# A change to a kernel

A Trainium2 kernel in Tile for eight cores. Each change is traced through the code before it is run; then its result is given, and at the end why.

## The inputs

From the reference program:

~~~python
kernel_name = 'mk_decoder_postln_d1_seqx_r2_f0848a'
~~~

The reference program's inputs, by name, type and shape, before any split over the cores:

~~~text
x: bfloat16 [16, 256, 2048]
ctx_4096: bfloat16 [16, 256, 2048]
L0_attn_bv_q: bfloat16 [4, 512]
L0_attn_bv_k: bfloat16 [4, 512]
L0_attn_bv_v: bfloat16 [4, 512]
L0_xattn_Wq: bfloat16 [512, 256]
L0_xattn_Wk: bfloat16 [512, 256]
L0_xattn_Wv: bfloat16 [512, 256]
L0_xattn_Wo: bfloat16 [256, 512]
L0_xattn_bo: bfloat16 [256]
L0_xattn_g: bfloat16 [1, 256, 1]
L0_ffn_router_w: bfloat16 [4, 2048]
L0_ffn_A: bfloat16 [4, 16, 2048]
L0_ffn_B: bfloat16 [4, 2048, 16]
~~~

## The kernel

This version passes the check below. Parts that the changes do not touch are left out, as marked.

~~~python
import random
from concourse import mybir, bass
from concourse.masks import make_identity
from concourse.libnrt import PhysicalAddress, get_dma_mask_from_physical, logical_to_physical_core_id
BF = mybir.dt.bfloat16
F32 = mybir.dt.float32
A = mybir.AluOpType
AF = mybir.ActivationFunctionType
AX = mybir.AxisListType
ET = mybir.EngineType
NB = 2
T = 256
D = 2048
H = 4
EPS = 1e-5
BANKS = 8
def input_shard_spec():
    c8 = ("core_a", "core_b", "hbm")
    return {"x": (c8, None, None), "ctx_4096": (c8, None, None)}
def _phys(logical):
    return logical_to_physical_core_id(logical, 0, trn_type="TRN2")
class Obj:
    def __init__(self, plan, name, alloc=None, slot=None, t=None):
        self.name, self.alloc, self.t = name, alloc, t
        self.writer, self.readers, self.touch = {}, {}, set()
        self.base = set()
        self.psum = False
        if slot is not None:
            prev = plan.slots.get(slot)
            if prev is not None:
                self.prev = prev
                self.base = prev.touch
            plan.slots[slot] = self
class Plan:
    def __init__(self):
        self.ops, self.slots = [], {}
    def op(self, forms, r=(), w=(), alloc=(), after=(), lat=0.0):
        i = len(self.ops)
        deps = set(after)
        def norm(x):
            return x if isinstance(x, tuple) else (x, None)
        for x in r:
            o, p = norm(x)
            for k in (list(o.writer) if p is None else [p, None]):
                if k in o.writer:
                    deps.add(o.writer[k])
            deps |= o.base
            o.readers.setdefault(p, set()).add(i)
            o.touch.add(i)
        for x in w:
            o, p = norm(x)
            deps |= o.base
            for k in (set(o.writer) | set(o.readers) if p is None else {p, None}):
                if k in o.writer:
                    deps.add(o.writer[k])
                deps |= o.readers.get(k, set())
            if p is None:
                o.writer, o.readers = {None: i}, {}
            else:
                o.writer[p] = i
                o.readers[p] = set()
            o.touch.add(i)
        deps.discard(i)
        self.ops.append(dict(i=i, forms=forms, deps=deps, alloc=list(alloc), lat=lat, objs=[norm(x)[0] for x in list(r) + list(w)]))
        return i
# ... lines 66 to 99 left out
        def arm(i):
            est[i] = []
            for f in ops[i]["forms"]:
                rt = 0.0
                for d in ops[i]["deps"]:
                    t = done[d] + (0.12 if eng_of[d] == f[0] else 0.2)
                    if t > rt:
                        rt = t
                est[i].append((rt, f))
# ... lines 109 to 166 left out
        return dict(finish=max(done), order=order, start=start, done=done, eng=eng_of, where=where)
# ... lines 168 to 214 left out
        self.finish = best["finish"]
        return best["order"]
def kernel(tc, ins, outs):
    nc = tc.nc
    V, S, G, PE, SP = nc.vector, nc.scalar, nc.gpsimd, nc.tensor, nc.sync
    x, ctx, out = ins["x"], ins["ctx_4096"], outs[0]
    rsd = [nc.dram_tensor(f"rsd{k}", [8, 1024], BF) for k in range(2)]
    rx = [nc.dram_tensor(f"rx{k}", [7, 128, D], BF) for k in range(4)]
    with (
        tc.tile_pool(name="const", bufs=1) as cp,
        tc.tile_pool(name="main", bufs=1) as up,
        tc.tile_pool(name="psum", bufs=1, space=bass.MemoryType.PSUM) as pp,
        tc.collective(replica_groups=[list(range(8))], shared_outs=[r[:] for r in rx], sems=4) as cc,
    ):
        plan = Plan()
        op = plan.op
        def sb(name, shape, dtype=BF, slot=None):
            tag = slot or name
            return Obj(plan, name, lambda: up.tile(list(shape), dtype, name=name, tag=tag, bufs=1), slot)
        def ps(name, n=512, dtype=F32):
            o = Obj(plan, name)
            o.psum = True
            o.alloc = lambda: pp.tile([128, n], dtype, name=name, tag=f"bank{o.bank}", bufs=1)
            return o
        def psb(name):
            return ps(name, 1024, BF)
        def have(t, name):
            return Obj(plan, name, t=t)
        def pe(cost, fn, **k):
            return op([("PE", cost, fn)], **k)
        def dve(cost, fn, **k):
            return op([("DVE", cost, fn)], **k)
        def act(cost, fn, **k):
            return op([("ACT", cost, fn)], **k)
        def pool(cost, fn, **k):
            return op([("POOL", cost, fn)], **k)
        def evac(ca, cd, fn, **k):
            return op([("ACT", ca, lambda: fn(S.copy)), ("DVE", cd, lambda: fn(V.tensor_copy))], **k)
        def load(cost, fn, w):
            return op([("LOAD", cost, fn)], w=w, lat=2.9)
# ... lines 255 to 261 left out
        def v4(o, lo, a):
            return o.t[:, lo:lo + 1024].rearrange("p (a c) -> p a c", a=a)
        def wk_raw(): return v4(raw0, 0, 4)
        def wq_raw(): return v4(raw0, 1024, 4)
        def wo_raw(): return v4(raw0, 2048, 2)
        def wv(): return v4(raw0, 3072, 4)
        def ld_in(o, src, i):
            return lambda: SP.dma_start(out=o.t[:, :, i * 1024:i * 1024 + 1024],
                                        in_=src.rearrange("(a p) d -> p a d", p=128)[:, :, i * 1024:i * 1024 + 1024])
        def ld_bv():
            for i, nm in enumerate(("q", "k", "v")):
                S.dma_start(out=bvr.t[16 * i:16 * i + 16, :],
                            in_=ins[f"L0_attn_bv_{nm}"].rearrange("h (a p) -> (h a) p", p=128))
        def ld_w(dst, nm):
            return lambda: SP.dma_start(out=dst(), in_=ins[nm].rearrange("(a p) c -> p a c", p=128))
        def ld_small():
            with nc.allow_non_contiguous_dma(reason="two 256-element vectors"):
                SP.dma_start(out=bog.t[:, 0, :], in_=ins["L0_xattn_bo"].rearrange("(a p) -> p a", p=128))
                SP.dma_start(out=bog.t[:, 1, :], in_=ins["L0_xattn_g"].rearrange("o (a p) u -> p (o a u)", p=128))
        def ld_a():
            SP.dma_start(out=raw1.t[0:64, 0:D], in_=ins["L0_ffn_A"].rearrange("e r f -> (e r) f"))
            SP.dma_start(out=raw1.t[64:68, 0:D], in_=ins["L0_ffn_router_w"][:, :])
        def ld_b():
            SP.dma_start(out=raw1.t[:, D:D + 1024].rearrange("p (e l r) -> p e l r", e=4, l=16),
                         in_=ins["L0_ffn_B"].rearrange("e (p l) r -> p e l r", l=16))
# ... lines 287 to 306 left out
        ident = cp.tile([128, 128], BF, name="ident")
        ones = cp.tile([128, 128], BF, name="ones")
        mask = cp.tile([128, 384], BF, name="mask")
        blk = cp.tile([128, 2], BF, name="blk")
        mhalf = cp.tile([128, 1], F32, name="mhalf")
        ind = cp.tile([128, 8, 128], BF, name="ind")
        rsb = [cp.tile([128, 4, 32], BF, name=f"rsb{i}") for i in range(2)]
        tri = cp.tile([128, 4, 4], F32, name="tri")
        def constants():
# ... lines 316 to 330 left out
            e1 = cp.tile([128, 16], BF, name="e1")
            V.tensor_add(e1[:], ident[:, 0:16], ident[:, 32:48])
            e2 = cp.tile([128, 16], BF, name="e2")
# ... lines 334 to 339 left out
        def warmup():
            for i in range(36):
                PE.matmul(warm.t[:], lhsT=ones[:], rhs=ones[:], start=True, stop=True)
# ... lines 343 to 350 left out
        def f_bsg():
            V.tensor_scalar(bsg.t[:], bvT.t[:], 0.0, 2.0, A.is_ge, A.mult)
            V.tensor_scalar(bsg.t[:], bsg.t[:], -1.0, None, A.add)
            V.tensor_mul(wsg.t[:], bsg.t[:, 0:16], bsg.t[:, 16:32])
        dve(0.5, f_bsg, r=[bvT], w=[bsg, wsg])
        pe(0.06, lambda: PE.matmul(tal.t[:], lhsT=ones[:], rhs=babs.t[:], start=True, stop=True), r=[babs], w=[tal], alloc=[tal])
        def f_al():
            V.reduce_sum(alpha.t[:], tal.t[:].rearrange("p (g a) -> p g a", a=4), axis=AX.X)
            V.scalar_tensor_tensor(ch.t[:], alpha.t[:, 0:4], 2.0 * (512 ** -0.5) / (512.0 * 512.0), alpha.t[:, 4:8], A.mult, A.mult)
            V.tensor_scalar(av.t[:], alpha.t[:, 8:12], 0.5 / 512.0, None, A.mult)
        dve(0.5, f_al, r=[tal], w=[alpha, ch, av])
        def f_sgn():
            V.tensor_scalar(sgn.t[:], sgn.t[:], 0.0, 2.0, A.is_ge, A.mult)
            V.tensor_scalar(sgn.t[:], sgn.t[:], -1.0, None, A.add)
        dve(1.3, f_sgn, r=[sgn], w=[sgn])
        wkT = sb("wkT", (128, 2, 512)); wqT = sb("wqT", (128, 2, 512)); woT = sb("woT", (128, 4, 256))
        def wtr(name, dst, srcs, part):
            p = psb(name)
            def tr():
                for i, s_ in enumerate(srcs()):
                    PE.transpose(p.t[:, i * 128:i * 128 + 128], s_, ident[:])
            pe(0.54, tr, r=[(raw0, part)], w=[p], alloc=[p])
            evac(0.95, 0.62, lambda cpy: cpy(dst.t[:].rearrange("p a b -> p (a b)"), p.t[:]), r=[p], w=[dst])
        pT = sb("pT", (128, 2, 8, 256))
        def load_wk():
            wtr("t_wk", wkT, lambda: [wk_raw()[:, o, c * 128:c * 128 + 128] for c in range(2) for o in range(4)], "wk")
        def load_wq():
            wtr("t_wq", wqT, lambda: [wq_raw()[:, o, c * 128:c * 128 + 128] for c in range(2) for o in range(4)], "wq")
        def load_p():
            wtr("t_wo", woT, lambda: [wo_raw()[:, o, a * 128:a * 128 + 128] for a in range(4) for o in range(2)], "wo")
            for hp in range(4):
                q2 = [ps(f"pp{hp}{i}") for i in range(2)]
                def mm(hp=hp, q2=q2):
                    for ct in range(2):
                        for i in range(2):
                            PE.matmul(q2[i].t[:, ct * 256:ct * 256 + 256], lhsT=wv()[64 * i:64 * i + 64, hp, ct * 128:ct * 128 + 128],
                                      rhs=woT.t[64 * i:64 * i + 64, hp, :], start=True, stop=True, tile_position=(64 * i, 0))
                pe(0.4, mm, r=[(raw0, "wv"), woT], w=q2, alloc=q2)
                for i in range(2):
                    evac(0.5, 0.65, lambda cpy, hp=hp, i=i, q2=q2: cpy(pT.t[:, :, 2 * hp + i, :], q2[i].t[:].rearrange("p (c o) -> p c o", c=2)),
                         r=[q2[i]], w=[(pT, 2 * hp + i)])
        aT = sb("aT", (128, 16, 68)); bT = sb("bT", (64, D))
        def b_lm(): return raw1.t[:, D + 1024:2 * D].rearrange("p (l e r) -> p l e r", l=16, e=4)
        def load_ffn():
            for half in range(2):
                p = psb(f"t_a{half}")
                def tr(half=half, p=p):
                    for i in range(8):
                        f = half * 8 + i
                        PE.transpose(p.t[:, i * 68:(i + 1) * 68], raw1.t[0:68, f * 128:f * 128 + 128], ident[0:68, 0:68])
                pe(0.4, tr, r=[(raw1, "a")], w=[p], alloc=[p])
                evac(0.55, 0.38, lambda cpy, half=half, p=p: cpy(aT.t[:, half * 8:half * 8 + 8, :].rearrange("p a b -> p (a b)"), p.t[:, 0:544]),
                     r=[p], w=[(aT, half)])
            pool(1.0, lambda: G.tensor_copy(b_lm().rearrange("p l e r -> p e l r"), raw1.t[:, D:D + 1024].rearrange("p (e l r) -> p e l r", e=4, l=16)),
                 r=[(raw1, "b")], w=[(raw1, "lm")])
            for half in range(2):
                p = psb(f"t_b{half}")
                def tr(half=half, p=p):
                    for i in range(8):
                        PE.transpose(p.t[0:64, i * 128:i * 128 + 128], b_lm()[:, half * 8 + i].rearrange("p e r -> p (e r)"), ident[:])
                pe(0.54, tr, r=[(raw1, "lm")], w=[p], alloc=[p])
                dve(1.15, lambda half=half, p=p: V.tensor_copy(bT.t[:].rearrange("k (p l) -> k l p", l=16)[:, half * 8:half * 8 + 8, :],
                                                               p.t[0:64, :].rearrange("k (l p) -> k l p", p=128)),
                    r=[p], w=[(bT, half)])
        bo = sb("bo", (128, 2), F32); g16 = sb("g16", (128, 2), F32)
        def f_bog():
            V.tensor_copy(bo.t[:], bog.t[:, 0, :])
            V.tensor_scalar(g16.t[:], bog.t[:, 1, :], 16.0, None, A.mult)
        dve(0.2, f_bog, r=[bog], w=[bo, g16])
        junk = sb("junk", (128, 512))
        class Norm:
            def __init__(self, name, pre, key):
                self.name, self.pre, self.key = name, pre, key
                self.sums = sb(name + "_s", (128, 4), F32)
                self.ssq = sb(name + "_q", (128, 4), F32)
            def square(self, i):
                act(0.58, lambda: S.activation(junk.t[:], self.pre()[:, i * 512:i * 512 + 512], AF.Square, accum_out=self.ssq.t[:, i:i + 1]),
                    r=[self.key(i)], w=[(self.ssq, i), (junk, self.name + str(i))])
            def finish(self, extra_w=()):
                st = sb(self.name + "_st", (128, 5), F32)
                scr = sb(self.name + "_scr", (128, 8), F32)
                def a():
                    V.tensor_scalar(scr.t[:, 0:4], self.sums.t[:], -1.0 / D, 0.0, A.mult, A.add, accum_out=st.t[:, 0:1])
                    V.tensor_scalar(st.t[:, 1:2], st.t[:, 0:1], -1.0, None, A.mult)
                dve(0.3, a, r=[self.sums], w=[(scr, 0), (st, 0)])
                def b():
                    V.tensor_scalar(scr.t[:, 4:8], self.ssq.t[:], 1.0 / D, 0.0, A.mult, A.add, accum_out=st.t[:, 2:3])
                    V.scalar_tensor_tensor(st.t[:, 3:4], st.t[:, 0:1], st.t[:, 1:2], st.t[:, 2:3], A.mult, A.add)
                    V.tensor_scalar(st.t[:, 3:4], st.t[:, 3:4], 0.0, EPS, A.max, A.add)
                dve(0.55, b, r=[self.ssq, (st, 0)], w=[(scr, 1), (st, 1)])
                pool(0.55, lambda: G.tensor_tensor(st.t[:, 4:5], st.t[:, 3:4], mhalf[:, 0:1], A.pow), r=[(st, 1)], w=[(st, 2)])
                for i in range(2):
                    def ap(e, i=i):
                        sl = self.pre()[:, i * 1024:i * 1024 + 1024]
                        e.tensor_scalar(sl, sl, st.t[:, 0:1], st.t[:, 4:5], A.add, A.mult)
                    ks = [self.key(2 * i), self.key(2 * i + 1)]
                    op([("DVE", 0.46, lambda ap=ap: ap(V)), ("POOL", 1.25, lambda ap=ap: ap(G))], r=ks + [(st, 0), (st, 2)], w=ks)
        tanhs = []
        def attn(b):
            xb = xs[b]
            xT = sb(f"xT{b}", (128, 16, 256), slot="xT")
            xw = sb(f"xw{b}", (128, 16, 256), slot="xw")
            v = sb(f"v{b}", (128, 2, D), slot="v")
            at = sb(f"at{b}", (128, 4, 384), slot="at")
            for g in range(4):
                p = psb(f"t_x{b}{g}")
                def tr(g=g, p=p):
                    for i in range(4):
                        for tt in range(2):
                            PE.transpose(p.t[:, (i * 2 + tt) * 128:(i * 2 + tt) * 128 + 128],
                                         xb.t[:, tt, (g * 4 + i) * 128:(g * 4 + i) * 128 + 128], ident[:])
                pe(0.54, tr, r=[(xb, g // 2)], w=[p], alloc=[p])
                evac(0.95, 0.62, lambda cpy, g=g, p=p: cpy(xT.t[:, g * 4:g * 4 + 4, :].rearrange("p a b -> p (a b)"), p.t[:]), r=[p], w=[(xT, g)])
                def sg(g=g):
                    for i in range(4):
                        db = g * 4 + i
                        V.tensor_scalar(xw.t[:, db, :], xT.t[:, db, :], wsg.t[:, db:db + 1], None, A.mult)
                dve(0.8, sg, r=[(xT, g), wsg], w=[(xw, g)])
            for tt in range(2):
                for hf in range(2):
                    def vm(e, tt=tt, hf=hf):
                        sl = slice(hf * 1024, hf * 1024 + 1024)
                        e.tensor_tensor(v.t[:, tt, sl], xb.t[:, tt, sl], sgn.t[:, sl], A.mult)
                    op([("DVE", 0.6, lambda vm=vm: vm(V)), ("POOL", 2.15, lambda vm=vm: vm(G))], r=[(xb, hf), sgn], w=[(v, (tt, hf))])
            for h in range(H):
                sc = ps(f"sc{b}{h}", 384)
                def mm(h=h, sc=sc):
                    for st in range(2):
                        for k in range(4):
                            db = h * 4 + k
                            PE.matmul(sc.t[:, 256 * st:256 * st + (256 if st == 0 else 128)],
                                      lhsT=xw.t[:, db, st * 128:st * 128 + 128], rhs=xT.t[:, db, st * 128:256],
                                      start=(k == 0), stop=(k == 3))
                pe(0.82, mm, r=[(xT, h), (xw, h)], w=[sc], alloc=[sc])
                th = sb(f"th{b}{h}", (128, 384), slot=f"th{h % 2}")
                def tanh(h=h, sc=sc, th=th):
                    S.activation(th.t[:], sc.t[:], AF.Tanh, scale=ch.t[:, h:h + 1])
                tanhs.append(act(0.45, tanh, r=[sc, ch], w=[th]))
                dve(0.48, lambda h=h, th=th: V.scalar_tensor_tensor(at.t[:, h, :], th.t[:], 1.0, mask[:], A.add, A.mult), r=[th], w=[(at, h)])
            x1 = sb(f"x1_{b}", (128, 2, D))
            for tt in range(2):
                ln = Norm(f"ln1_{b}{tt}", lambda tt=tt: x1.t[:, tt], lambda i, tt=tt: (x1, (tt, i)))
                for h in range(H):
                    p = ps(f"av{b}{tt}{h}")
                    def mm(tt=tt, h=h, p=p):
                        for st in range(tt + 1):
                            c0 = 0 if tt == 0 else (128 if st == 0 else 256)
                            PE.matmul(p.t[:], lhsT=at.t[:, h, c0:c0 + 128], rhs=v.t[:, st, h * 512:h * 512 + 512], start=(st == 0), stop=(st == tt))
                    pe(0.27 * (tt + 1), mm, r=[(at, h)] + [(v, (st, h // 2)) for st in range(tt + 1)], w=[p], alloc=[p])
                    def ad(tt=tt, h=h, p=p, ln=ln):
                        sl = slice(h * 512, h * 512 + 512)
                        V.scalar_tensor_tensor(x1.t[:, tt, sl], p.t[:], av.t[:, h:h + 1], xb.t[:, tt, sl], A.mult, A.add,
                                               accum_out=ln.sums.t[:, h:h + 1])
                    dve(0.66, ad, r=[p, av, (xb, h // 2)], w=[(x1, (tt, h)), (ln.sums, h)])
                    ln.square(h)
                ln.finish()
            return x1
        def ctx_path(b):
            c = cs[b]
            cT = sb(f"cT{b}", (128, 16, 256), slot="cT")
            ek = [sb(f"ek{b}{i}", (128, 8, 512), slot=f"ek{i}") for i in range(2)]
            gacc = [ps(f"gacc{b}{i}") for i in range(2)]
            for g in range(4):
                p = psb(f"t_c{b}{g}")
                def tr(g=g, p=p):
                    for i in range(4):
                        for ct in range(2):
                            PE.transpose(p.t[:, (i * 2 + ct) * 128:(i * 2 + ct) * 128 + 128],
                                         c.t[:, ct, (g * 4 + i) * 128:(g * 4 + i) * 128 + 128], ident[:])
                pe(0.54, tr, r=[(c, g // 2)], w=[p], alloc=[p])
                evac(0.95, 0.62, lambda cpy, g=g, p=p: cpy(cT.t[:, g * 4:g * 4 + 4, :].rearrange("p a b -> p (a b)"), p.t[:]), r=[p], w=[(cT, g)])
                for i in range(4):
                    nt = g * 4 + i
                    p = ps(f"k{b}{nt}")
                    def mm(nt=nt, p=p):
                        for ct in range(2):
                            PE.matmul(p.t[:], lhsT=c.t[:, ct, nt * 128:nt * 128 + 128], rhs=wkT.t[:, ct, :], start=(ct == 0), stop=(ct == 1))
                    pe(0.54, mm, r=[(c, g // 2), wkT], w=[p], alloc=[p])
                    act(0.48, lambda nt=nt, p=p: S.activation(ek[nt // 8].t[:, nt % 8, :], p.t[:], AF.Exp), r=[p], w=[(ek[nt // 8], nt)])
                    def gm(nt=nt):
                        for ct in range(2):
                            PE.matmul(gacc[ct].t[:], lhsT=cT.t[:, nt, ct * 128:ct * 128 + 128], rhs=ek[nt // 8].t[:, nt % 8, :],
                                      start=(nt == 0), stop=(nt == 15))
                    pe(0.54, gm, r=[(cT, g), (ek[nt // 8], nt)], w=gacc, alloc=gacc if nt == 0 else ())
            zp = ps(f"z{b}", 4)
            def z():
                for ot in range(4):
                    for nt in range(16):
                        PE.matmul(zp.t[:, ot:ot + 1], lhsT=ek[nt // 8].t[:, nt % 8, ot * 128:ot * 128 + 128],
                                  rhs=ones[:, 0:1], start=(nt == 0), stop=(nt == 15))
            pe(1.7, z, r=ek, w=[zp], alloc=[zp])
            rz = sb(f"rz{b}", (128, 4), F32)
            dve(0.1, lambda: V.reciprocal(rz.t[:], zp.t[:]), r=[zp], w=[rz])
            gT = sb(f"gT{b}", (128, 2, 512), slot="gT")
            for ct in range(2):
                evac(0.5, 0.63, lambda cpy, ct=ct: cpy(gT.t[:, ct, :], gacc[ct].t[:]), r=[gacc[ct]], w=[(gT, ct)])
            mT = sb(f"mT{b}", (128, 4, 256))
            for ot in range(4):
                mp = ps(f"m{b}{ot}", 256)
                def mm(ot=ot, mp=mp):
                    for i in range(2):
                        h = 2 * ot + i
                        for ct in range(2):
                            PE.matmul(mp.t[64 * i:64 * i + 64, :], lhsT=gT.t[:, ct, h * 64:h * 64 + 64], rhs=pT.t[:, ct, h, :],
                                      start=(ct == 0), stop=(ct == 1), tile_position=(0, 64 * i))
                pe(0.35, mm, r=[gT, (pT, 2 * ot), (pT, 2 * ot + 1)], w=[mp], alloc=[mp])
                dve(0.4, lambda ot=ot, mp=mp: V.tensor_scalar(mT.t[:, ot, :], mp.t[:], rz.t[:, ot:ot + 1], 0.125, A.mult, A.mult), r=[mp, rz], w=[(mT, ot)])
            return mT
        def q_path(b, x1):
            sl = ("eqA", "eqB") if b == 0 else ("xT", "xw")
            eq = [sb(f"eq{b}{i}", (128, 2, D), slot=sl[i]) for i in range(2)]
            stp = ps(f"st{b}", 128)
            def stv(): return stp.t[:].rearrange("p (m h n) -> p m h n", m=2, h=8)
            for np_ in range(2):
                for i in range(2):
                    c = np_ * 2 + i
                    for ot in range(4):
                        p = ps(f"q{b}{c}{ot}")
                        def mm(c=c, ot=ot, p=p):
                            for ct in range(2):
                                PE.matmul(p.t[:], lhsT=wqT.t[:, ct, ot * 128:ot * 128 + 128], rhs=x1.t[:, ct, c * 512:c * 512 + 512],
                                          start=(ct == 0), stop=(ct == 1))
                        pe(0.54, mm, r=[wqT, (x1, (0, c)), (x1, (1, c))], w=[p], alloc=[p])
                        act(0.48, lambda c=c, ot=ot, p=p: S.activation(eq[ot // 2].t[:, ot % 2, c * 512:c * 512 + 512], p.t[:], AF.Exp),
                            r=[p], w=[(eq[ot // 2], (ot, 2 * c)), (eq[ot // 2], (ot, 2 * c + 1))])
                    def st(np_=np_, i=i):
                        for n2 in range(4):
                            nt = i * 4 + n2
                            n0 = np_ * 1024 + nt * 128
                            for ot in range(4):
                                PE.matmul(stv()[:, np_, 2 * ot:2 * ot + 2, nt], lhsT=eq[ot // 2].t[:, ot % 2, n0:n0 + 128], rhs=blk[:], start=True, stop=True)
                    pe(0.48, st, r=[(eq[ot // 2], (ot, 2 * c + u)) for ot in range(4) for u in range(2)], w=[(stp, c)],
                       alloc=[stp] if c == 0 else ())
                tr_ = psb(f"t_rs{b}{np_}")
                if b == 1:
                    r = have(rsb[np_], f"rsb{np_}")
                    def rc(np_=np_, r=r):
                        with nc.allow_low_precision(reason="softmax reciprocals as a bf16 matmul operand"):
                            V.reciprocal(r.t[:, :, 0:16].rearrange("p j (h i) -> p j h i", i=2),
                                         stp.t[:, np_ * 64:np_ * 64 + 64].rearrange("p (h j i) -> p j h i", h=8, j=4))
                    dve(0.48, rc, r=[(stp, 2 * np_), (stp, 2 * np_ + 1)], w=[r])
                    pe(0.1, lambda r=r, p=tr_: PE.transpose(p.t[:, 0:128], r.t[:].rearrange("p j k -> p (j k)"), ident[:]), r=[r], w=[tr_], alloc=[tr_])
                    rT = sb(f"rT{b}{np_}", (128, 128))
                    dve(0.14, lambda rT=rT, p=tr_: V.tensor_copy(rT.t[:], p.t[:, 0:128]), r=[tr_], w=[rT])
                    for j in range(4):
                        for otp in range(2):
                            rb = ps(f"rb{b}{np_}{otp}{j}")
                            def mm(otp=otp, j=j, rb=rb, rT=rT):
                                for o2 in range(2):
                                    for i in range(2):
                                        c0 = o2 * 256 + i * 128
                                        PE.matmul(rb.t[:, c0:c0 + 128], lhsT=ind[32 * j:32 * j + 32, (otp * 2 + o2) * 2 + i, :],
                                                  rhs=rT.t[32 * j:32 * j + 32, :], start=True, stop=True, tile_position=(32 * j, 0))
                            pe(0.31, mm, r=[rT], w=[rb], alloc=[rb])
                            def ml(np_=np_, otp=otp, j=j, rb=rb):
                                n0 = np_ * 1024 + j * 256
                                e = eq[otp].t[:, :, n0:n0 + 256]
                                V.tensor_mul(e, e, rb.t[:].rearrange("p (o n) -> p o n", o=2))
# ... lines 609 to 612 left out
                def rc(np_=np_, rs=rs):
                    with nc.allow_low_precision(reason="softmax reciprocals as a bf16 factor"):
                        V.reciprocal(rs.t[:], stp.t[:, np_ * 64:np_ * 64 + 64])
                dve(0.48, rc, r=[(stp, 2 * np_), (stp, 2 * np_ + 1)], w=[rs])
                pe(0.1, lambda rs=rs, p=tr_: PE.transpose(p.t[0:64, 0:128], rs.t[:], ident[:]), r=[rs], w=[tr_], alloc=[tr_])
                rT = sb(f"rT{b}{np_}", (64, 128))
                dve(0.14, lambda rT=rT, p=tr_: V.tensor_copy(rT.t[:], p.t[0:64, 0:128]), r=[tr_], w=[rT])
                rb = sb(f"rb{b}{np_}", (128, 4, 1024), slot="rb")
                d = rsd[np_]
                def wr(d=d, rT=rT):
                    SP.dma_start(out=d[:, :].rearrange("h (n p) -> (h n) p", p=128), in_=rT.t[:])
                def rd(d=d, rb=rb):
                    for h2 in range(2):
                        SP.dma_start(out=rb.t[64 * h2:64 * h2 + 64],
                                     in_=d[:, :].rearrange("(o t) n -> t o n", t=2)[h2].partition_broadcast(64))
# ... lines 628 to 630 left out
                for otp in range(2):
                    def ml(np_=np_, otp=otp, rb=rb):
                        e = eq[otp].t[:, :, np_ * 1024:np_ * 1024 + 1024]
                        V.tensor_mul(e, e, rb.t[:, 2 * otp:2 * otp + 2, :])
                    ks = [(eq[otp], (otp * 2 + o2, np_ * 4 + j)) for o2 in range(2) for j in range(4)]
                    dve(1.15, ml, r=[rb] + ks, w=ks)
            return eq
        def xout(b, x1, qn, mT):
            t = sb(f"t{b}", (128, 2, D), slot=f"xin{b}")
            sq = sb(f"sq{b}", (128, 2, D), slot=f"cin{b}")
            ln = [Norm(f"ln2_{b}{o}", lambda o=o: t.t[:, o], lambda i, o=o: (t, (o, i))) for o in range(2)]
            for c in range(4):
                sl = slice(c * 512, c * 512 + 512)
                for o in range(2):
                    p = ps(f"o{b}{c}{o}")
                    def mm(o=o, p=p, sl=sl):
                        for ot in range(4):
                            PE.matmul(p.t[:], lhsT=mT.t[:, ot, o * 128:o * 128 + 128], rhs=qn[ot // 2].t[:, ot % 2, sl],
                                      start=(ot == 0), stop=(ot == 3))
                    pe(1.07, mm, r=[mT] + [(qn[ot // 2], (ot, 2 * c + u)) for ot in range(4) for u in range(2)], w=[p], alloc=[p])
                    op([("ACT", 0.57, lambda o=o, p=p, sl=sl: S.activation(t.t[:, o, sl], p.t[:], AF.Identity, bias=bo.t[:, o:o + 1])),
                        ("DVE", 0.66, lambda o=o, p=p, sl=sl: V.tensor_scalar(t.t[:, o, sl], p.t[:], bo.t[:, o:o + 1], None, A.add))],
                       r=[p, bo], w=[(t, (o, c))])
                def f_sq(e, sl=sl):
                    e.tensor_tensor(sq.t[:, :, sl], t.t[:, :, sl], t.t[:, :, sl], A.mult)
                ks = [(t, (o, c)) for o in range(2)]
                op([("DVE", 0.6, lambda f=f_sq: f(V)), ("POOL", 2.2, lambda f=f_sq: f(G))], r=ks, w=[(sq, c)])
                ss = ps(f"ss{b}{c}")
                def mm(sl=sl, ss=ss):
                    for ct in range(2):
                        PE.matmul(ss.t[:], lhsT=ones[:], rhs=sq.t[:, ct, sl], start=(ct == 0), stop=(ct == 1))
                pe(0.54, mm, r=[(sq, c)], w=[ss], alloc=[ss])
                lg = sb(f"lnss{b}{c}", (128, 512), F32, slot=f"lnss{c % 2}")
                rbc = sb(f"rbc{b}{c}", (128, 512), slot=f"rbc{c % 2}")
                def f_ln(lg=lg, ss=ss):
                    S.activation(lg.t[:], ss.t[:], AF.Ln)
                act(0.5, f_ln, r=[ss], w=[lg], after=[table])
                act(0.5, lambda lg=lg, rbc=rbc: S.activation(rbc.t[:], lg.t[:], AF.Exp, scale=-0.5), r=[lg], w=[rbc])
                def tm(sl=sl, rbc=rbc):
                    V.tensor_scalar(rbc.t[:], rbc.t[:], 1e12, None, A.min)
                    V.tensor_mul(t.t[:, :, sl], t.t[:, :, sl], rbc.t[:].unsqueeze(1).to_broadcast([128, 2, 512]))
                dve(0.95, tm, r=[rbc] + ks, w=[rbc] + ks)
                for o in range(2):
                    def ad(o=o, c=c, sl=sl):
                        V.scalar_tensor_tensor(t.t[:, o, sl], t.t[:, o, sl], g16.t[:, o:o + 1], x1.t[:, o, sl], A.mult, A.add,
                                               accum_out=ln[o].sums.t[:, c:c + 1])
                    dve(0.66, ad, r=[(t, (o, c)), g16, (x1, (o, c))], w=[(t, (o, c)), (ln[o].sums, c)])
                    ln[o].square(c)
            for o in range(2):
                ln[o].finish()
            return t
        sends, stored = [], []
        def ffn(b, x2, tt):
            k = b * 2 + tt
            x2T = sb(f"x2T{k}", (128, 16, 128), slot=f"x2T{k % 2}")
            for g in range(2):
                p = psb(f"t_x2{k}{g}")
                def tr(g=g, p=p):
                    for i in range(8):
                        f = g * 8 + i
                        PE.transpose(p.t[:, i * 128:i * 128 + 128], x2.t[:, tt, f * 128:f * 128 + 128], ident[:])
                pe(0.54, tr, r=[(x2, (tt, 2 * g)), (x2, (tt, 2 * g + 1))], w=[p], alloc=[p])
                evac(0.95, 0.62, lambda cpy, g=g, p=p: cpy(x2T.t[:, g * 8:g * 8 + 8, :].rearrange("p a b -> p (a b)"), p.t[:]), r=[p], w=[(x2T, g)])
            mp = ps(f"mid{k}", 68)
            def mm():
                for f in range(16):
                    PE.matmul(mp.t[:], lhsT=x2T.t[:, f, :], rhs=aT.t[:, f, :], start=(f == 0), stop=(f == 15))
            pe(0.7, mm, r=[x2T, aT], w=[mp], alloc=[mp])
            nmx = sb(f"nmx{k}", (128, 1), F32); ex = sb(f"ex{k}", (128, 4), F32); lgs = sb(f"lgs{k}", (128, 4), F32)
            gt = sb(f"gt{k}", (128, 4, 4), F32); eqt = sb(f"eqt{k}", (128, 4, 4), F32); rank = sb(f"rank{k}", (128, 4), F32)
            se = sb(f"se{k}", (128, 1), F32); gm = sb(f"gm{k}", (128, 4, 16)); rse = sb(f"rse{k}", (128, 2), F32); gmT = sb(f"gmT{k}", (64, 128))
            dve(0.12, lambda: V.tensor_reduce(nmx.t[:], mp.t[:, 64:68], axis=AX.X, op=A.max, negate=True), r=[mp], w=[nmx])
            act(0.2, lambda: S.activation(ex.t[:], mp.t[:, 64:68], AF.Exp, bias=nmx.t[:]), r=[mp, nmx], w=[ex])
            def rk():
                V.tensor_copy(lgs.t[:], mp.t[:, 64:68])
                lj = lgs.t[:].unsqueeze(1).to_broadcast([128, 4, 4])
                le = lgs.t[:].unsqueeze(2).to_broadcast([128, 4, 4])
                V.tensor_tensor(gt.t[:], lj, le, A.is_gt)
                V.tensor_tensor(eqt.t[:], lj, le, A.is_equal)
                V.tensor_mul(eqt.t[:], eqt.t[:], tri[:])
                V.tensor_add(gt.t[:], gt.t[:], eqt.t[:])
                V.reduce_sum(rank.t[:], gt.t[:], axis=AX.X)
            dve(1.1, rk, r=[mp], w=[lgs, gt, eqt, rank])
            def gmf():
                V.scalar_tensor_tensor(ex.t[:], rank.t[:], 2.0, ex.t[:], A.is_lt, A.mult, accum_out=se.t[:])
                V.tensor_tensor(gm.t[:], mp.t[:, 0:64].rearrange("p (e r) -> p e r", r=16), ex.t[:].unsqueeze(2).to_broadcast([128, 4, 16]), A.mult)
            dve(0.4, gmf, r=[rank, ex, mp], w=[ex, se, gm])
            tg = psb(f"t_gm{k}")
            pe(0.1, lambda: PE.transpose(tg.t[0:64, 0:128], gm.t[:].rearrange("p e r -> p (e r)"), ident[:]), r=[gm], w=[tg], alloc=[tg])
            dve(0.14, lambda: V.tensor_copy(gmT.t[:], tg.t[0:64, 0:128]), r=[tg], w=[gmT])
            def rs():
                V.tensor_scalar(rse.t[:, 0:1], se.t[:], 0.25, None, A.mult)
                V.reciprocal(rse.t[:, 1:2], rse.t[:, 0:1])
            dve(0.25, rs, r=[se], w=[rse])
            y = sb(f"y{k}", (128, D), slot=f"y{k % 3}")
            ln = Norm(f"ln3_{k}", lambda: y.t[:], lambda i: (y, i))
            for i in range(4):
                p = ps(f"d{k}{i}")
                sl = slice(i * 512, i * 512 + 512)
                pe(0.31, lambda p=p, sl=sl: PE.matmul(p.t[:], lhsT=gmT.t[:], rhs=bT.t[:, sl], start=True, stop=True), r=[gmT, bT], w=[p], alloc=[p])
                dve(0.66, lambda p=p, sl=sl, i=i: V.scalar_tensor_tensor(y.t[:, sl], p.t[:], rse.t[:, 1:2], x2.t[:, tt, sl], A.mult, A.add,
                                                                         accum_out=ln.sums.t[:, i:i + 1]),
                    r=[p, rse, (x2, (tt, i))], w=[(y, i), (ln.sums, i)])
                ln.square(i)
            ln.finish()
            sent = Obj(plan, f"sent{k}")
            op([("OUT", 5.4, lambda: send(b, tt, y.t))], r=[y], w=[sent], lat=5.2)
            op([("OUT", 12.7, lambda: store(b, tt, y.t))], r=[y, sent], after=list(stored), lat=2.5)
            stored[:] = [len(plan.ops) - 1]
        def send(b, tt, y):
            k = b * 2 + tt
            first_send = not sends
            sends.append(k)
            for arm in tc.SwitchCoreId([ET.Pool], n=128):
                r = arm.logical % 8
                chip = arm.logical - r
                p0 = _phys(chip)
                if r == 0:
                    if first_send:
                        cc.wait_entry_barrier(synchronizes=[q[:] for q in rx])
                    n = sum(bin(get_dma_mask_from_physical(_phys(chip + j), p0)).count("1") for j in range(1, 8))
                    cc.wait_inc(cc.sems[k], n, acquire=[rx[k][:]])
                else:
                    pa = PhysicalAddress.from_phys(p0)
                    cc.remote_dma(rx[k][r - 1], y[:], remote_sem=cc.sems[k], pid=pa.pnc, routing_id=pa.rid,
                                  dma_engine_mask=get_dma_mask_from_physical(arm.pa.phys, p0))
        def store(b, tt, y):
            k = b * 2 + tt
            for arm in tc.SwitchCoreId([ET.SP], n=128):
                if arm.logical % 8 == 0:
                    SP.dma_start(out=out[b, tt * 128:tt * 128 + 128, :], in_=y[:])
                    SP.dma_start(out=out.rearrange("(r b) t n -> r b t n", b=2)[1:8, b, tt * 128:tt * 128 + 128, :], in_=rx[k][:])
        x1a = attn(0)
        load_wk()
        load_wq()
        load_p()
        x1b = attn(1)
        table = act(1.3, lambda: S.preload_act_table_set("natural_log_exp_and_others"), after=list(tanhs))
        load_ffn()
        m = [ctx_path(0), None]
        q0 = q_path(0, x1a)
        x2a = xout(0, x1a, q0, m[0])
        for tt in range(2):
            ffn(0, x2a, tt)
        m[1] = ctx_path(1)
        q1 = q_path(1, x1b)
        x2b = xout(1, x1b, q1, m[1])
        for tt in range(2):
            ffn(1, x2b, tt)
        order = plan.schedule()
        print("PLAN", plan.finish)
        constants()
        n_ld = len(loads)
        with tc.manual_schedule(engines={ET.PE, ET.Activation, ET.DVE, ET.Pool}):
            for i, f in order:
                o = plan.ops[i]
                for ob in o["objs"]:
                    if ob.t is None and ob.alloc is not None:
                        ob.t = ob.alloc()
                f[2]()
~~~

## The check

Each version is built for the chip and then run in the instruction-level simulator with its race detector on. The run must end, and the outputs must be finite and agree with the reference within bounds. A version can fail by a data race, a semaphore race, a deadlock, NaN or inf, wrong values, a read of memory that it has not written, or a refusal by the build. The simulator fills memory that was never written with NaN and refuses most reads of bytes that still belong to an earlier tile. Tile gives a tile its slot at its first write; tiles of one tag take their slots in the order in which the code first writes them, while other ready work may be reordered; a deadlock over slots is found when the kernel is built.

## Change 1, to the kernel above

~~~diff
--- before.py
+++ after.py
@@ -389,6 +389,7 @@
                 for i in range(2):
                     evac(0.5, 0.65, lambda cpy, hp=hp, i=i, q2=q2: cpy(pT.t[:, :, 2 * hp + i, :], q2[i].t[:].rearrange("p (c o) -> p c o", c=2)),
                          r=[q2[i]], w=[(pT, 2 * hp + i)])
+        asum = sb("asum", (128, 68), F32)
         aT = sb("aT", (128, 16, 68)); bT = sb("bT", (64, D))
         def b_lm(): return raw1.t[:, D + 1024:2 * D].rearrange("p (l e r) -> p l e r", l=16, e=4)
         def load_ffn():
@@ -401,6 +402,12 @@
                 pe(0.4, tr, r=[(raw1, "a")], w=[p], alloc=[p])
                 evac(0.55, 0.38, lambda cpy, half=half, p=p: cpy(aT.t[:, half * 8:half * 8 + 8, :].rearrange("p a b -> p (a b)"), p.t[:, 0:544]),
                      r=[p], w=[(aT, half)])
+            ap = ps("asum", 68)
+            def asm():
+                for f in range(16):
+                    PE.matmul(ap.t[:], lhsT=ones[:], rhs=aT.t[:, f, :], start=(f == 0), stop=(f == 15))
+            pe(0.7, asm, r=[aT], w=[ap], alloc=[ap])
+            dve(0.15, lambda: V.tensor_copy(asum.t[:], ap.t[:]), r=[ap], w=[asum])
             pool(1.0, lambda: G.tensor_copy(b_lm().rearrange("p l e r -> p e l r"), raw1.t[:, D:D + 1024].rearrange("p (e l r) -> p e l r", e=4, l=16)),
                  r=[(raw1, "b")], w=[(raw1, "lm")])
             for half in range(2):
@@ -426,9 +433,10 @@
             def square(self, i):
                 act(0.58, lambda: S.activation(junk.t[:], self.pre()[:, i * 512:i * 512 + 512], AF.Square, accum_out=self.ssq.t[:, i:i + 1]),
                     r=[self.key(i)], w=[(self.ssq, i), (junk, self.name + str(i))])
-            def finish(self, extra_w=()):
-                st = sb(self.name + "_st", (128, 5), F32)
+            def stats(self, eps=None):
+                self.st = sb(self.name + "_st", (128, 5), F32)
                 scr = sb(self.name + "_scr", (128, 8), F32)
+                st = self.st
                 def a():
                     V.tensor_scalar(scr.t[:, 0:4], self.sums.t[:], -1.0 / D, 0.0, A.mult, A.add, accum_out=st.t[:, 0:1])
                     V.tensor_scalar(st.t[:, 1:2], st.t[:, 0:1], -1.0, None, A.mult)
@@ -436,9 +444,15 @@
                 def b():
                     V.tensor_scalar(scr.t[:, 4:8], self.ssq.t[:], 1.0 / D, 0.0, A.mult, A.add, accum_out=st.t[:, 2:3])
                     V.scalar_tensor_tensor(st.t[:, 3:4], st.t[:, 0:1], st.t[:, 1:2], st.t[:, 2:3], A.mult, A.add)
-                    V.tensor_scalar(st.t[:, 3:4], st.t[:, 3:4], 0.0, EPS, A.max, A.add)
-                dve(0.55, b, r=[self.ssq, (st, 0)], w=[(scr, 1), (st, 1)])
+                    V.tensor_scalar(st.t[:, 3:4], st.t[:, 3:4], 0.0, EPS if eps is None else eps.t[:], A.max, A.add)
+                dve(0.55, b, r=[self.ssq, (st, 0)] + ([] if eps is None else [eps]), w=[(scr, 1), (st, 1)])
                 pool(0.55, lambda: G.tensor_tensor(st.t[:, 4:5], st.t[:, 3:4], mhalf[:, 0:1], A.pow), r=[(st, 1)], w=[(st, 2)])
+            def eps_below(self):
+                e = sb(self.name + "_e", (128, 1), F32)
+                pool(0.15, lambda: G.tensor_scalar(e.t[:], self.st.t[:, 3:4], EPS, None, A.mult), r=[(self.st, 1)], w=[e])
+                return e
+            def apply(self):
+                st = self.st
                 for i in range(2):
                     def ap(e, i=i):
                         sl = self.pre()[:, i * 1024:i * 1024 + 1024]
@@ -488,6 +502,7 @@
                 tanhs.append(act(0.45, tanh, r=[sc, ch], w=[th]))
                 dve(0.48, lambda h=h, th=th: V.scalar_tensor_tensor(at.t[:, h, :], th.t[:], 1.0, mask[:], A.add, A.mult), r=[th], w=[(at, h)])
             x1 = sb(f"x1_{b}", (128, 2, D))
+            lns = []
             for tt in range(2):
                 ln = Norm(f"ln1_{b}{tt}", lambda tt=tt: x1.t[:, tt], lambda i, tt=tt: (x1, (tt, i)))
                 for h in range(H):
@@ -503,8 +518,9 @@
                                                accum_out=ln.sums.t[:, h:h + 1])
                     dve(0.66, ad, r=[p, av, (xb, h // 2)], w=[(x1, (tt, h)), (ln.sums, h)])
                     ln.square(h)
-                ln.finish()
-            return x1
+                ln.stats()
+                lns.append(ln)
+            return x1, lns
         def ctx_path(b):
             c = cs[b]
             cT = sb(f"cT{b}", (128, 16, 256), slot="cT")
@@ -556,7 +572,31 @@
                 pe(0.35, mm, r=[gT, (pT, 2 * ot), (pT, 2 * ot + 1)], w=[mp], alloc=[mp])
                 dve(0.4, lambda ot=ot, mp=mp: V.tensor_scalar(mT.t[:, ot, :], mp.t[:], rz.t[:, ot:ot + 1], 0.125, A.mult, A.mult), r=[mp, rz], w=[(mT, ot)])
             return mT
-        def q_path(b, x1):
+        def fold(b, x1, lns):
+            wq = sb(f"wq{b}", (128, 2, 512), slot="wq")
+            nm = sb(f"nm{b}", (128, 2))
+            gs = sb(f"gs{b}", (128, 2), F32)
+            qb = sb(f"qb{b}", (128, 4), F32)
+            for tt in range(2):
+                st = lns[tt].st
+                op([("DVE", 0.26, lambda tt=tt, st=st: V.tensor_scalar(wq.t[:, tt, :], wqT.t[:, tt, :], st.t[:, 4:5], None, A.mult)),
+                    ("POOL", 0.7, lambda tt=tt, st=st: G.tensor_scalar(wq.t[:, tt, :], wqT.t[:, tt, :], st.t[:, 4:5], None, A.mult))],
+                   r=[(st, 2), wqT], w=[(wq, tt)])
+                pool(0.15, lambda tt=tt, st=st: G.tensor_copy(nm.t[:, tt:tt + 1], st.t[:, 0:1]), r=[(st, 0)], w=[(nm, tt)])
+                def f_gs(tt=tt, st=st):
+                    G.tensor_tensor(gs.t[:, tt:tt + 1], st.t[:, 3:4], st.t[:, 4:5], A.mult)
+                    G.tensor_tensor(gs.t[:, tt:tt + 1], gs.t[:, tt:tt + 1], g16.t[:, tt:tt + 1], A.mult)
+                pool(0.3, f_gs, r=[(st, 1), (st, 2), g16], w=[(gs, tt)])
+            qp = ps(f"qb{b}", 4)
+            def mm():
+                for ot in range(4):
+                    for ct in range(2):
+                        PE.matmul(qp.t[:, ot:ot + 1], lhsT=wq.t[:, ct, ot * 128:ot * 128 + 128], rhs=nm.t[:, ct:ct + 1], start=(ct == 0), stop=(ct == 1))
+            pe(0.25, mm, r=[wq, nm], w=[qp], alloc=[qp])
+            dve(0.1, lambda: V.tensor_copy(qb.t[:], qp.t[:]), r=[qp], w=[qb])
+            return x1, wq, qb, gs, [ln.eps_below() for ln in lns]
+        def q_path(b, att):
+            x1, wq, qb = att[:3]
             sl = ("eqA", "eqB") if b == 0 else ("xT", "xw")
             eq = [sb(f"eq{b}{i}", (128, 2, D), slot=sl[i]) for i in range(2)]
             stp = ps(f"st{b}", 128)
@@ -568,11 +608,11 @@
                         p = ps(f"q{b}{c}{ot}")
                         def mm(c=c, ot=ot, p=p):
                             for ct in range(2):
-                                PE.matmul(p.t[:], lhsT=wqT.t[:, ct, ot * 128:ot * 128 + 128], rhs=x1.t[:, ct, c * 512:c * 512 + 512],
+                                PE.matmul(p.t[:], lhsT=wq.t[:, ct, ot * 128:ot * 128 + 128], rhs=x1.t[:, ct, c * 512:c * 512 + 512],
                                           start=(ct == 0), stop=(ct == 1))
-                        pe(0.54, mm, r=[wqT, (x1, (0, c)), (x1, (1, c))], w=[p], alloc=[p])
-                        act(0.48, lambda c=c, ot=ot, p=p: S.activation(eq[ot // 2].t[:, ot % 2, c * 512:c * 512 + 512], p.t[:], AF.Exp),
-                            r=[p], w=[(eq[ot // 2], (ot, 2 * c)), (eq[ot // 2], (ot, 2 * c + 1))])
+                        pe(0.54, mm, r=[wq, (x1, (0, c)), (x1, (1, c))], w=[p], alloc=[p])
+                        act(0.48, lambda c=c, ot=ot, p=p: S.activation(eq[ot // 2].t[:, ot % 2, c * 512:c * 512 + 512], p.t[:], AF.Exp, bias=qb.t[:, ot:ot + 1]),
+                            r=[p, qb], w=[(eq[ot // 2], (ot, 2 * c)), (eq[ot // 2], (ot, 2 * c + 1))])
                     def st(np_=np_, i=i):
                         for n2 in range(4):
                             nt = i * 4 + n2
@@ -635,7 +675,8 @@
                     ks = [(eq[otp], (otp * 2 + o2, np_ * 4 + j)) for o2 in range(2) for j in range(4)]
                     dve(1.15, ml, r=[rb] + ks, w=ks)
             return eq
-        def xout(b, x1, qn, mT):
+        def xout(b, att, qn, mT):
+            x1, gs, e1 = att[0], att[3], att[4]
             t = sb(f"t{b}", (128, 2, D), slot=f"xin{b}")
             sq = sb(f"sq{b}", (128, 2, D), slot=f"cin{b}")
             ln = [Norm(f"ln2_{b}{o}", lambda o=o: t.t[:, o], lambda i, o=o: (t, (o, i))) for o in range(2)]
@@ -672,15 +713,16 @@
                 dve(0.95, tm, r=[rbc] + ks, w=[rbc] + ks)
                 for o in range(2):
                     def ad(o=o, c=c, sl=sl):
-                        V.scalar_tensor_tensor(t.t[:, o, sl], t.t[:, o, sl], g16.t[:, o:o + 1], x1.t[:, o, sl], A.mult, A.add,
+                        V.scalar_tensor_tensor(t.t[:, o, sl], t.t[:, o, sl], gs.t[:, o:o + 1], x1.t[:, o, sl], A.mult, A.add,
                                                accum_out=ln[o].sums.t[:, c:c + 1])
-                    dve(0.66, ad, r=[(t, (o, c)), g16, (x1, (o, c))], w=[(t, (o, c)), (ln[o].sums, c)])
+                    dve(0.66, ad, r=[(t, (o, c)), (gs, o), (x1, (o, c))], w=[(t, (o, c)), (ln[o].sums, c)])
                     ln[o].square(c)
             for o in range(2):
-                ln[o].finish()
-            return t
+                ln[o].stats(e1[o])
+            return t, ln
         sends, stored = [], []
-        def ffn(b, x2, tt):
+        def ffn(b, x2ln, tt):
+            x2, l2 = x2ln[0], x2ln[1][tt]
             k = b * 2 + tt
             x2T = sb(f"x2T{k}", (128, 16, 128), slot=f"x2T{k % 2}")
             for g in range(2):
@@ -696,25 +738,30 @@
                 for f in range(16):
                     PE.matmul(mp.t[:], lhsT=x2T.t[:, f, :], rhs=aT.t[:, f, :], start=(f == 0), stop=(f == 15))
             pe(0.7, mm, r=[x2T, aT], w=[mp], alloc=[mp])
-            nmx = sb(f"nmx{k}", (128, 1), F32); ex = sb(f"ex{k}", (128, 4), F32); lgs = sb(f"lgs{k}", (128, 4), F32)
+            nmx = sb(f"nmx{k}", (128, 1), F32); ex = sb(f"ex{k}", (128, 4), F32);
             gt = sb(f"gt{k}", (128, 4, 4), F32); eqt = sb(f"eqt{k}", (128, 4, 4), F32); rank = sb(f"rank{k}", (128, 4), F32)
             se = sb(f"se{k}", (128, 1), F32); gm = sb(f"gm{k}", (128, 4, 16)); rse = sb(f"rse{k}", (128, 2), F32); gmT = sb(f"gmT{k}", (64, 128))
-            dve(0.12, lambda: V.tensor_reduce(nmx.t[:], mp.t[:, 64:68], axis=AX.X, op=A.max, negate=True), r=[mp], w=[nmx])
-            act(0.2, lambda: S.activation(ex.t[:], mp.t[:, 64:68], AF.Exp, bias=nmx.t[:]), r=[mp, nmx], w=[ex])
+            md = sb(f"md{k}", (128, 68), F32)
+            st2 = l2.st
+            dve(0.16, lambda: V.scalar_tensor_tensor(md.t[:], asum.t[:], st2.t[:, 0:1], mp.t[:], A.mult, A.add), r=[asum, (st2, 0), mp], w=[md])
+            def f_nmx():
+                V.tensor_reduce(nmx.t[:], md.t[:, 64:68], axis=AX.X, op=A.max, negate=True)
+                V.tensor_mul(nmx.t[:], nmx.t[:], st2.t[:, 4:5])
+            dve(0.25, f_nmx, r=[md, (st2, 2)], w=[nmx])
+            act(0.2, lambda: S.activation(ex.t[:], md.t[:, 64:68], AF.Exp, bias=nmx.t[:], scale=st2.t[:, 4:5]), r=[md, nmx, (st2, 2)], w=[ex])
             def rk():
-                V.tensor_copy(lgs.t[:], mp.t[:, 64:68])
-                lj = lgs.t[:].unsqueeze(1).to_broadcast([128, 4, 4])
-                le = lgs.t[:].unsqueeze(2).to_broadcast([128, 4, 4])
+                lj = md.t[:, 64:68].unsqueeze(1).to_broadcast([128, 4, 4])
+                le = md.t[:, 64:68].unsqueeze(2).to_broadcast([128, 4, 4])
                 V.tensor_tensor(gt.t[:], lj, le, A.is_gt)
                 V.tensor_tensor(eqt.t[:], lj, le, A.is_equal)
                 V.tensor_mul(eqt.t[:], eqt.t[:], tri[:])
                 V.tensor_add(gt.t[:], gt.t[:], eqt.t[:])
                 V.reduce_sum(rank.t[:], gt.t[:], axis=AX.X)
-            dve(1.1, rk, r=[mp], w=[lgs, gt, eqt, rank])
+            dve(0.95, rk, r=[md], w=[gt, eqt, rank])
             def gmf():
                 V.scalar_tensor_tensor(ex.t[:], rank.t[:], 2.0, ex.t[:], A.is_lt, A.mult, accum_out=se.t[:])
-                V.tensor_tensor(gm.t[:], mp.t[:, 0:64].rearrange("p (e r) -> p e r", r=16), ex.t[:].unsqueeze(2).to_broadcast([128, 4, 16]), A.mult)
-            dve(0.4, gmf, r=[rank, ex, mp], w=[ex, se, gm])
+                V.tensor_tensor(gm.t[:], md.t[:, 0:64].rearrange("p (e r) -> p e r", r=16), ex.t[:].unsqueeze(2).to_broadcast([128, 4, 16]), A.mult)
+            dve(0.4, gmf, r=[rank, ex, md], w=[ex, se, gm])
             tg = psb(f"t_gm{k}")
             pe(0.1, lambda: PE.transpose(tg.t[0:64, 0:128], gm.t[:].rearrange("p e r -> p (e r)"), ident[:]), r=[gm], w=[tg], alloc=[tg])
             dve(0.14, lambda: V.tensor_copy(gmT.t[:], tg.t[0:64, 0:128]), r=[tg], w=[gmT])
@@ -732,7 +779,8 @@
                                                                          accum_out=ln.sums.t[:, i:i + 1]),
                     r=[p, rse, (x2, (tt, i))], w=[(y, i), (ln.sums, i)])
                 ln.square(i)
-            ln.finish()
+            ln.stats(l2.eps_below())
+            ln.apply()
             sent = Obj(plan, f"sent{k}")
             op([("OUT", 5.4, lambda: send(b, tt, y.t))], r=[y], w=[sent], lat=5.2)
             op([("OUT", 12.7, lambda: store(b, tt, y.t))], r=[y, sent], after=list(stored), lat=2.5)
@@ -768,11 +816,13 @@
         table = act(1.3, lambda: S.preload_act_table_set("natural_log_exp_and_others"), after=list(tanhs))
         load_ffn()
         m = [ctx_path(0), None]
+        x1a = fold(0, *x1a)
         q0 = q_path(0, x1a)
         x2a = xout(0, x1a, q0, m[0])
         for tt in range(2):
             ffn(0, x2a, tt)
         m[1] = ctx_path(1)
+        x1b = fold(1, *x1b)
         q1 = q_path(1, x1b)
         x2b = xout(1, x1b, q1, m[1])
         for tt in range(2):
~~~

### Trace

1. The hunks, in order.
   - `load_ffn`: new SBUF `asum` (128,68) F32, and a new PSUM object `ps("asum", 68)` filled by 16 matmuls and copied out.
   - `Norm`: `finish` is split into `stats(eps)`, `eps_below` and `apply`; `st` becomes an attribute; new tiles `<name>_e`.
   - `attn`: LN1 gets `stats` only; the return value becomes `x1, lns`.
   - `fold`: new `wq{b}` (tag `wq`), `nm`, `gs`, `qb`, PSUM `qb{b}`.
   - `q_path`: reads `wq` in place of `wqT`, and Exp gains a bias.
   - `xout`: `gs` replaces `g16`; LN2 gets `stats(e1[o])` only.
   - `ffn`: `lgs` is removed and `md` added; the router and gate read `md`; LN3 runs `stats` with a new eps, then `apply`.
   - Driver: two `fold` calls.

2. `asum`. `PE.matmul(ap.t[:], lhsT=ones[:], rhs=aT.t[:, f, :], start=(f == 0), stop=(f == 15))`. At f=0 the bits are cleared and columns 0..67 are written; f=1..15 add. With an all-ones 128x128 stationary operand, every output partition holds the sum over 128 partitions and 16 blocks, which is the column sum of A over D=2048. Is `aT` complete by then? `r=[aT]` with part None collects both writers, (aT,0) and (aT,1). The evacuation writes all 68 columns on 128 partitions before any read.

3. `stats`. Op `a` writes st columns 0,1 (key 0), `b` writes 2,3 (key 1), and Pool's pow writes 4 (key 2). Column 0 is -mean, since the scale is -1/D. Column 1 is +mean, so column 3 is -mean² + E[x²], clamped at zero, plus eps. Column 4 is column 3 to the power held in `mhalf`; the `constants` body is left out, but this use of it is unchanged. The new operand `eps.t[:]` is a (128,1) F32 pointer scalar beside the immediate 0.0. The Trainium skill (DVE: scalar operands) says a pointer scalar can be any dtype and only two pointers must share one, so this is legal. `eps` is in the op's `r` list, so its tile is allocated by its writer first.

4. Is each `_e` tile written before its reader? LN1: `fold` returns `[ln.eps_below() for ln in lns]` before `xout` calls `ln[o].stats(e1[o])`. LN2: `ln.stats(l2.eps_below())` evaluates the argument first, so the Pool op gets the lower index. It reads (st,1), written in `xout`. Each Norm has `eps_below` called at most once, so tags such as `ln1_00_e` do not repeat.

5. Query fold. The intended normalised row is (r_t + st0_t)·rstd_t. The contraction is over tokens: `x1.t[:, ct, ...]` has tokens on partitions, as does `wqT.t[:, ct, :]`. Scaling `wqT` row-wise by st[:,4] gives Σ wq·r, and the rest is Σ wq·st0. `qp` column ot gets this for ot*128..+127, with `start=(ct == 0)`. For ot=0 both ct matmuls finish before ot=1 clears the bank bits, so the later clear damages no open group. The bias `qb.t[:, ot:ot + 1]` has matching partitions. `qb` is copied to SBUF as F32 and listed in `r`. Correct for ot=0, 1 and 3.

6. Is `wq` overwritten for b=1 while b=0 still reads it? `wq1` takes slot "wq"; its `base` is the same set as `wq0.touch`, and `fold(1)` comes after `q_path(0)`, so all q matmuls of b=0 are dependencies. The first writes come in that order, whether DVE or Pool is chosen. Tile adds the actual waits.

7. Residual in `xout`. Wanted: t·g16 + (r-µ)·rstd. Multiplying by σ=1/rstd gives t·g16·σ + r - µ. `f_gs` computes st3·st4 = (var+eps)·(var+eps)^-½ = σ, then times g16. The code leaves out -µ, a constant along the row, which LN2 removes. The variance grows by σ² = st3, so eps must become EPS·st3, exactly what `eps_below` gives. Index: o is the 128-token half in `t.t[:, o, sl]`, as tt is in `x1.t[:, tt]`; `gs` part o matches. The apply of LN1 is gone; the x1 readers that came after it, the q matmuls and `ad`, expect raw values. Both keep (x1,(tt,c)) dependencies.

8. `ffn`. mp = x2·A, raw. `md = asum*st0 + mp`, one PSUM input and one SBUF input, legal. True mid = rstd·md. `nmx = -max(md)*rstd`; Exp runs with `scale=st2.t[:, 4:5]`, giving exp(rstd·(md-max)). `ch` is already an AP scale, so the form exists. Rank is invariant under rstd>0. `gm` omits rstd, so y' = x2 + ffn(md)·rse equals y/rstd2 apart from a constant row shift. LN3's eps EPS·st3 of LN2 is the matching factor. The second stage is linear once gates are fixed, so the scaling goes through.

9. Was anything still using `lgs` or the applied x2? `rk` now uses `md.t[:, 64:68]` broadcasts, and `lgs` has no other printed use. The transposes read raw `t` after `ad` through (x2,(tt,2g)) keys. The add for y reads raw x2 too. Only LN3 calls `apply`, with y keys 0..3, before `send`, which reads all of y. Numerical range: raw rows are input-sized residuals; bf16 rounding of unnormalised data is relative, and one rounding pass disappears.

10. Engine legality. Pool touches `st`, `e`, `nm`, `gs`, `wqT` and `wq`, all SBUF. The two instructions of `f_gs` read and write the same partitions, so each Q7 core reads its own results; Tile tracks the dependency. `nm` is bf16 and is an ordinary rhs. Table sets: no new activation function; the new bias and scale operands do not change the set.

11. PSUM. `ap` and `qp` are each declared through `alloc`, one bank each, first written on PE. Could their banks make a cycle? `qp` needs only `wq` and `nm`, then is freed by one copy. `gacc` (2) and `stp` (1) do not wait on each other through it. The body of `schedule` is left out, so the bank choice is not seen.

12. Space. Large printed tiles, bytes per partition: xin/cin 32768, eqA/eqB 16384, x1 16384, xT/xw/v 24576, cT+ek 24576, pT 8192, rb 8192, y 12288, x2T 8192, gT+mT 6144, lnss/rbc 6144, at/th 4608, wkT/wqT/woT 6144, aT/bT 6272, junk 1024: 181888. `sgn` adds 4096, constants near 4000, small tiles near 6400: about 196400. `raw0` and `raw1` are 8192 each, so 212800 if they own slots, against about 208 KiB; if they share slots (their width equals that of `eqA`/`eqB`), about 16 KiB is free. Added: wq 2048, asum 272, md 4x272, less lgs, plus small tiles, about 4 KiB. The declarations of `raw0` and `raw1` are left out, so the total cannot be formed. This stays the open risk.

13. Duplicate names: "asum" and "qb0" exist in both SBUF and PSUM pools. Their tags differ by pool ("asum" against `bank{o.bank}`), so no slot is shared; the printed code shows no use of the name as a key.

14. Weighing. The algebra closes in all three norms, including eps, and every new name has a writer before its reader. No ordering fault was found. The riskiest new access is `wq` shared across batches, closed by `self.base = prev.touch`. The remaining risk is a build refusal for space. The forecast is a pass.

Verdict before the run: it passes the check (chance of passing: 75 in 100).

### Result

The version passed the check.

## Why change 1 passed

A near version read memory that it had not written, or went out of bounds:

~~~text
concourse.bass_interp.WorkerFailure: Worker process crashed during simulation: 1 (exit code 1), 2 (exit code 1), 3 (exit code 1), 4 (exit code 1), 5 (exit code 1), 6 (exit code 1), 7 (exit code 1), 8 (exit code 1)
Worker 1 raised RuntimeError: Attempt to read data for sbuf tensor wqT_544 (id: 59) accessed memory that's uninitialized
(The other workers' errors are in this exception's `raised`, and on stderr.)
~~~

From that version to this one (the hunks that bear on the fault; one other is left out):

~~~diff
--- before.py
+++ after.py
@@ -521,26 +521,5 @@
                 ln.stats()
                 lns.append(ln)
-            wq = sb(f"wq{b}", (128, 2, 512), slot="wq")
-            nm = sb(f"nm{b}", (128, 2))
-            gs = sb(f"gs{b}", (128, 2), F32)
-            qb = sb(f"qb{b}", (128, 4), F32)
-            for tt in range(2):
-                st = lns[tt].st
-                op([("DVE", 0.26, lambda tt=tt, st=st: V.tensor_scalar(wq.t[:, tt, :], wqT.t[:, tt, :], st.t[:, 4:5], None, A.mult)),
-                    ("POOL", 0.7, lambda tt=tt, st=st: G.tensor_scalar(wq.t[:, tt, :], wqT.t[:, tt, :], st.t[:, 4:5], None, A.mult))],
-                   r=[(st, 2), wqT], w=[(wq, tt)])
-                pool(0.15, lambda tt=tt, st=st: G.tensor_copy(nm.t[:, tt:tt + 1], st.t[:, 0:1]), r=[(st, 0)], w=[(nm, tt)])
-                def f_gs(tt=tt, st=st):
-                    G.tensor_tensor(gs.t[:, tt:tt + 1], st.t[:, 3:4], st.t[:, 4:5], A.mult)
-                    G.tensor_tensor(gs.t[:, tt:tt + 1], gs.t[:, tt:tt + 1], g16.t[:, tt:tt + 1], A.mult)
-                pool(0.3, f_gs, r=[(st, 1), (st, 2), g16], w=[(gs, tt)])
-            qp = ps(f"qb{b}", 4)
-            def mm():
-                for ot in range(4):
-                    for ct in range(2):
-                        PE.matmul(qp.t[:, ot:ot + 1], lhsT=wq.t[:, ct, ot * 128:ot * 128 + 128], rhs=nm.t[:, ct:ct + 1], start=(ct == 0), stop=(ct == 1))
-            pe(0.25, mm, r=[wq, nm], w=[qp], alloc=[qp])
-            dve(0.1, lambda: V.tensor_copy(qb.t[:], qp.t[:]), r=[qp], w=[qb])
-            return x1, wq, qb, gs, [ln.eps_below() for ln in lns]
+            return x1, lns
         def ctx_path(b):
             c = cs[b]
@@ -594,4 +573,27 @@
                 dve(0.4, lambda ot=ot, mp=mp: V.tensor_scalar(mT.t[:, ot, :], mp.t[:], rz.t[:, ot:ot + 1], 0.125, A.mult, A.mult), r=[mp, rz], w=[(mT, ot)])
             return mT
+        def fold(b, x1, lns):
+            wq = sb(f"wq{b}", (128, 2, 512), slot="wq")
+            nm = sb(f"nm{b}", (128, 2))
+            gs = sb(f"gs{b}", (128, 2), F32)
+            qb = sb(f"qb{b}", (128, 4), F32)
+            for tt in range(2):
+                st = lns[tt].st
+                op([("DVE", 0.26, lambda tt=tt, st=st: V.tensor_scalar(wq.t[:, tt, :], wqT.t[:, tt, :], st.t[:, 4:5], None, A.mult)),
+                    ("POOL", 0.7, lambda tt=tt, st=st: G.tensor_scalar(wq.t[:, tt, :], wqT.t[:, tt, :], st.t[:, 4:5], None, A.mult))],
+                   r=[(st, 2), wqT], w=[(wq, tt)])
+                pool(0.15, lambda tt=tt, st=st: G.tensor_copy(nm.t[:, tt:tt + 1], st.t[:, 0:1]), r=[(st, 0)], w=[(nm, tt)])
+                def f_gs(tt=tt, st=st):
+                    G.tensor_tensor(gs.t[:, tt:tt + 1], st.t[:, 3:4], st.t[:, 4:5], A.mult)
+                    G.tensor_tensor(gs.t[:, tt:tt + 1], gs.t[:, tt:tt + 1], g16.t[:, tt:tt + 1], A.mult)
+                pool(0.3, f_gs, r=[(st, 1), (st, 2), g16], w=[(gs, tt)])
+            qp = ps(f"qb{b}", 4)
+            def mm():
+                for ot in range(4):
+                    for ct in range(2):
+                        PE.matmul(qp.t[:, ot:ot + 1], lhsT=wq.t[:, ct, ot * 128:ot * 128 + 128], rhs=nm.t[:, ct:ct + 1], start=(ct == 0), stop=(ct == 1))
+            pe(0.25, mm, r=[wq, nm], w=[qp], alloc=[qp])
+            dve(0.1, lambda: V.tensor_copy(qb.t[:], qp.t[:]), r=[qp], w=[qb])
+            return x1, wq, qb, gs, [ln.eps_below() for ln in lns]
         def q_path(b, att):
             x1, wq, qb = att[:3]
@@ -815,4 +817,5 @@
         load_ffn()
         m = [ctx_path(0), None]
+        x1a = fold(0, *x1a)
         q0 = q_path(0, x1a)
         x2a = xout(0, x1a, q0, m[0])
~~~

The easiest place to break is the order in which the operations are registered. `op` derives dependencies only from operations already recorded: `if k in o.writer: deps.add(o.writer[k])`. A read registered before its writer therefore gets no edge to it. The scaling of `wq` reads `wqT`, and `wqT` is written only by the evacuation that `load_wq()` registers.

In the near version the scaling sat inside `attn`. The driver runs `x1a = attn(0)` before `load_wk()` and `load_wq()`, so `wqT.writer` was empty for batch 0 and the scaling had no edge to the fill. The evacuation, registered later, instead took the scaling as an earlier reader (`deps |= o.readers.get(k, set())`), so the plan put the read before the write. The run reported `wqT_544` as uninitialized. The rule comes from the code of `Plan.op`; the message names the tensor. Batch 0's scaling is the only reader of `wqT` registered before `load_wq()`, since batch 1's comes after it.

Here the scaling stands in `fold`, and `x1a = fold(0, *x1a)` follows `load_wq()`, `load_p()` and `load_ffn()`. So `r=[(st, 2), wqT]` finds the writer. `asum` follows the same rule: its matmuls are registered after both `aT` evacuations, and `ffn` reads it later.

The arithmetic also holds: the rows are left unscaled, `gs` multiplies the cross-attention term by the standard deviation, and `EPS` times `st.t[:, 3:4]` keeps the next norm's epsilon consistent.

On a chip. No chip run of this version is shown, and a pass in the simulator leaves that open.

The trace in hindsight. No step decided it. Step 2 checked that the writers of `aT` come first, and step 4 checked `_e`, but step 5 took `wqT` as filled, and no step compared `fold` with `load_wq()`, the real risk. Step 10's list of what Pool touches omits `g16`, which `f_gs` reads; it is in SBUF too, so the conclusion stands. Step 12's listed figures do add to 181888, but its later totals are estimates, and the step rested on the left-out declarations of `raw0` and `raw1`. Step 11 left bank choice open because of `schedule`; the run settles for this version that the build finds space and that the plan does not deadlock.

To carry over. When a kernel's planner takes dependencies only from operations already registered, check for each new or moved read that the call registering its writer comes earlier in the driver, here `load_wq()` before the scaling of `wqT`.
